# A change to a kernel

A Trainium2 kernel in raw Bass. Each change is traced through the code before it is run; then its result is given, and at the end why.

## The inputs

The reference program's inputs, by name, type and shape:

~~~text
x: float32 [6250, 256]
src: int32 [100000]
dst: int32 [100000]
edge_weight: float32 [100000]
L0_mix_W_qk: float32 [2, 256, 256]
L0_mix_b_qk: float32 [2, 256]
L0_mix_W_v: float32 [256, 256]
L0_mix_b_v: float32 [256]
L0_mix_gamma: float32 [256]
L0_mix_beta: float32 [256]
L0_ffn_gamma: float32 [256]
L0_ffn_beta: float32 [256]
L0_ffn_Wr: float32 [256, 8]
L0_ffn_br: float32 [8]
L0_ffn_W1: float32 [8, 256, 512]
L0_ffn_b1: float32 [8, 512]
L0_ffn_W2: float32 [8, 512, 256]
L0_ffn_b2: float32 [8, 256]
~~~

## The kernel

This version passes the check below. Parts that the changes do not touch are left out, as marked.

~~~python
from contextlib import ExitStack
import concourse.bass as bass
from concourse import mybir
F32 = mybir.dt.float32
BF16 = mybir.dt.bfloat16
I32 = mybir.dt.int32
U32 = mybir.dt.uint32
ALU = mybir.AluOpType
ACT = mybir.ActivationFunctionType
AX_X = mybir.AxisListType.X
P = 128
PI = 3.141592653589793
MAGIC = 12582912.0
TURN_HI = 6.28125
TURN_MID = 0.0019350051879882812
TURN_LO = 2.0 * PI - TURN_HI - TURN_MID
def gnn_layer(nc, x, src, dst, edge_weight, W_qk, b_qk, W_v, b_v, bn_gamma, bn_beta,
              gamma, beta, Wr, br, W1, b1, W2, b2, out):
    N, D = x.shape
    NE = src.shape[0]
    NX, _, H = W1.shape
    KB = D // P
    NT = (N + P - 1) // P
# ... lines 24 to 26 left out
    EP = 125
    EL = NE // EP
# ... lines 29 to 32 left out
    G = 4
# ... lines 34 to 37 left out
    GRP = 4 * P
# ... lines 39 to 45 left out
    DC = D + 2 * NX + 2
    AVG = D + 2 * NX
# ... lines 48 to 52 left out
    with ctx:
        def sb(name, shape, dt=F32):
            return ctx.enter_context(nc.sbuf_tensor(name, shape, dt))
# ... lines 56 to 90 left out
        prep = Carve(R3)
        i_f, j_f, g_i, g_j, cnt, incl, theta, turn = [prep(EL, parts=EP) for _ in range(8)]
        i_raw, j_raw = incl.bitcast(I32), cnt.bitcast(I32)
# ... lines 94 to 101 stand in the diff
        chunk = Carve(R1)
# ... lines 103 to 110 left out
        tb16 = chunk(G, dt=BF16)
# ... lines 112 to 132 left out
        wk, wv, Pacc, wq, wqT, bn = [soft(KB, D) for _ in range(6)]
        bvB = soft(D)
        addrow = Pacc.rearrange("p k d -> p (k d)")[:, 0:DC]
        addhi = Pacc.rearrange("p k d -> p (k d)")[:, DC:DC + DC // 2].bitcast(BF16)
        turned0 = soft(KB, D)
# ... lines 138 to 143 stand in the diff
        xm = [moe(DM) for _ in range(2)]
# ... lines 145 to 151 left out
        ident = sb("ident", [P, P])
        identb = sb("identb", [P, P], BF16)
        tri = sb("tri", [P, P])
        trib = sb("trib", [P, P], BF16)
        ones = sb("ones", [P, P])
# ... lines 157 to 166 left out
        seen = sb("seen", [P, 2, G])
        found = sb("found", [P, 3, G])
        Mrot = sb("Mrot", [P, KB, D])
        comb = sb("comb", [P, KB, DC])
        small = sb("small", [P, 16])
        bq_c = sb("bq_c", [P, KB])
        bk_c = sb("bk_c", [P, KB])
        bng_c = sb("bng_c", [P, KB])
        bnb_c = sb("bnb_c", [P, KB])
        gam_c = sb("gam_c", [P, KB])
        bet_c = sb("bet_c", [P, KB])
        wr_s = sb("wr_s", [P, KB, NX])
        wrg = sb("wrg", [P, KB, NX])
        add_c = sb("add_c", [P, KB])
        stdv = sb("stdv", [P, NT])
        brB = sb("brB", [P, NX])
        b1c = sb("b1c", [P, NX, H // P])
        addparts = sb("addparts", [96, DC], BF16)
# ... lines 185 to 195 left out
        ssum = sb("ssum", [P, KB])
        rsum = sb("rsum", [P, KB])
        n_groups_i = sb("n_groups_i", [1, 1], I32)
# ... lines 199 to 204 stand in the diff
        raw = sb("raw", [P, 2, 4, NX])
# ... lines 206 to 238 left out
        bank = [twin_banks[i // 2][:, 512 * (i % 2):512 * (i % 2) + 512] for i in range(8)]
# ... lines 240 to 243 left out
        TB, apV, misc = bank[4], bank[5], bank[7]
        apM = [bank[6][:, 0:D], bank[5][:, D:2 * D]]
        S = {}
        for n in ("const consts tables edges keys_loaded wload xld0a xld0b xld1 xld2 xld3 xld4 xld5 xld_tail sines cnt_ready poff_ready counts_own dve act pool pe recs_out ends_in "
                  "xn_ready xT_psum xT_done keys_psum ebias_ready exp_done exT_psum exT_done "
                  "mix_psum mix_acc LT_psum o1_psum W_done o2_psum Y_done Jt_own V_psum V_done M_psum M_done "
                  "blk_seen rows_in pos_seen recs_in sought_next found_own flds_own flds_ready TB_psum marks_ready Lready B_own B_ready GT_psum GT_done Rt_ready ST_ready Y_ready D_psum D_done "
                  "incl_out ends_out rec_out rstd_ready stats_own setup_dve ngroups combT_ok comb_pe comb_dve parts_own setup_own wrg_ok x2_psum x2_done "
                  "std_need squared std_done scl_ready z_ready msk_ready rank_psum slot_ready "
# ... lines 253 to 259 stand in the diff
            return nc.Fori(lo, hi, engines=bass.OrderedEngineSet([eng.engine]), head_slot={eng.engine: 0})
        def chain(eng, s):
            n = [0]
            def link(ins):
                n[0] += 1
                ins.then_inc(s, 1)
                eng.wait_ge(s, n[0])
            link.n = n
            return link
# ... lines 269 to 271 left out
        def settle(eng):
            eng.sem_inc(S["dve_settled"] if eng is nc.vector else S["pool_settled"], 1)
        def bcast_row(ap, n):
            return ap.rearrange("(a n) -> a n", a=1).broadcast_to([P, n])
        sub, v1, v2, v3, lim, isj, sg, twin, dj, tgt, oth, cs, co, csb, cob, single, lastw = [fld[:, i, :] for i in range(17)]
# ... lines 277 to 282 stand in the diff
            return v.rearrange("p (a d) -> p a d", a=1).broadcast_to([v.shape[0], nt, v.shape[1]])
        def half_of(q, h):
            return 2 * q - 1 + h if q else 0
        def group(q):
# ... lines 287 to 293 stand in the diff
        def _(sp):
# ... lines 295 to 297 left out
            for half, part in enumerate("ab"):
                sp.dma_start(x_all[:, 4 * half:4 * half + 4, :], xg_src[:, 4 * half:4 * half + 4, :]).then_inc(S["xld0" + part], 16)
# ... lines 300 to 308 left out
            for dstt, s in ((bq_c, b_qk[0]), (bng_c, bn_gamma), (bnb_c, bn_beta), (gam_c, gamma), (bet_c, beta)):
                with nc.allow_non_contiguous_dma(reason="one column of a small vector"):
                    sp.dma_start(dstt[:, :], s.rearrange("(k p) -> p k", p=P)).then_inc(S["wload"], 16)
            for dstt, s, n in ((bvB, b_v, D), (brB, br, NX)):
                sp.dma_start(dstt[:, :], bcast_row(s, n)).then_inc(S["wload"], 16)
            with nc.allow_non_contiguous_dma(reason="one column of a small vector"):
                sp.dma_start(b1c[:, :, :].rearrange("p e c -> p (e c)"), b1.rearrange("e (c p) -> p (e c)", p=P)).then_inc(S["b1_loaded"], 16)
            sp.wait_ge(S["recs_out"], 1)
            with nc.allow_non_contiguous_dma(reason="four words per partition"):
                sp.dma_start(ends_d, incl.rearrange("p (c l) -> p c l", l=BL)[:, :, BL - 1]).then_inc(S["ends_out"], 16)
            sp.dma_start(incl_out, incl[:, :]).then_inc(S["incl_out"], 16)
            sp.wait_ge(S["ends_out"], 16)
            sp.wait_ge(S["xn_ready"], 3)
            sp.dma_start(ends, ends_d.rearrange("a b -> (a b)").rearrange("(o n) -> o n", o=1).broadcast_to([P, NB])).then_inc(S["ends_in"], 16)
            sp.wait_ge(S["sines"], 2)
# ... lines 324 to 330 stand in the diff
                if e:
# ... lines 332 to 378 left out
        def _(pool):
# ... lines 380 to 407 left out
            link(nc.gpsimd.affine_select(out=tri[:, :], in_=tri[:, :], compare_op=ALU.is_ge, fill=1.0,
                                         base=0, pattern=[[-1, P]], channel_multiplier=1))
# ... lines 410 to 430 left out
            TSp(cnt, incl, -1.0, 2.0, ALU.mult, ALU.add).then_inc(S["cnt_ready"], 1)
# ... lines 432 to 435 left out
            link(TTp(g_j, i_f, j_f, ALU.subtract))
            link(TSp(rec[:, :, 7], g_j, 0.0, None, ALU.is_equal))
            part_turn = i_f
# ... lines 439 to 444 stand in the diff
            link(TSp(turn, theta, 0.0, None, ALU.max))
            link(TSp(part_turn, theta, 0.0, None, ALU.min))
# ... lines 447 to 456 stand in the diff
                settle(pool)
            def gather_blocks(k):
# ... lines 459 to 463 left out
                nc.gpsimd.tensor_copy(idx[:, 0, :], found[:, 1, :]).then_inc(S["idx_set"], 1)
                pool.wait_ge(S["idx_set"], k * 2 + 1)
                settle(pool)
                TSp(sought[:, :], sought[:, :], float(CAP * G), None, ALU.add).then_inc(S["sought_next"], 1)
# ... lines 468 to 485 left out
            def fields(k):
# ... lines 487 to 516 left out
                nc.gpsimd.tensor_copy(tb16, tgt).then_inc(S["flds_ready"], 1)
# ... lines 518 to 525 left out
            pool.wait_ge(S["xn_ready"], NG12 + 1)
            nc.gpsimd.memset(Bmat[:, :, :], 0.0)
            nc.gpsimd.memset(Jt[:, :, :], 0.0)
            nc.gpsimd.memset(keep[:, :, :], 1.0)
# ... lines 530 to 542 stand in the diff
                    out=send_d, out_offset=bass.IndirectOffsetOnAxis(ap=slot_all[0:r, t, c:c + 1], axis=0),
                    in_=row_all[0:r, t, :], in_offset=None).then_inc(S["next_sent" if c else "top_sent"], 16)
            for q in range(NG12 + 1):
# ... lines 546 to 596 left out
        def _(act):
# ... lines 598 to 602 left out
            def deviations(i):
                act.wait_ge(S["xstats_ok"], i + 1)
                t0, t1 = BATCH[i]
                nc.scalar.activation(stdv[:, t0:t1], mv[:, t0:t1, 1], ACT.Sqrt, bias=eps).then_inc(S["act"], 1)
            def norm_rows(q, b, W=GRP):
                nt, r = (W + P - 1) // P, W % P or P
                at_least(act, S["mix_psum"], q - 2)
                for t in range(nt):
                    tt = q * 4 + t
                    last = nc.scalar.activation(xng[b][0:r, t, :], x_all[0:r, bass.ds(tt, 1), :].rearrange("p a d -> p (a d)"), ACT.Identity,
                                                bias=nmr[0:r, bass.ds(tt, 1)], scale=rstd[0:r, bass.ds(tt, 1)])
                last.then_inc(S["xn_ready"], 1)
            def search(k, gs):
                at_least(act, S["sought_next"], k)
                for g in gs:
                    last = nc.scalar.activation(junk[:, g, :], ends, ACT.Sign, bias=sought[:, g:g + 1], scale=-1.0,
                                                accum_out=seen[:, 0, g:g + 1])
                if gs[-1] == G - 1:
                    last.then_inc(S["blk_seen"], 1)
            def search_in(k, gs):
                act.wait_ge(S["rows_in"], k * (16 * G) + 16 * G)
                for g in gs:
                    last = nc.scalar.activation(rows[:, g, :], rows[:, g, :], ACT.Sign, bias=sought_in[:, g:g + 1], scale=-1.0,
                                                accum_out=seen[:, 1, g:g + 1])
                if gs[-1] == G - 1:
                    last.then_inc(S["pos_seen"], 1)
            def turned_in(q, W=GRP):
                act.wait_ge(S["xT_psum"], q + 1)
                for kb in range(KB):
                    last = nc.scalar.activation(xnT[:, kb, bass.ds(q * GRP, W)], bank[kb][:, 0:W], ACT.Copy)
                last.then_inc(S["xT_done"], 1)
            def exps(q, W=GRP):
# ... lines 635 to 637 left out
                for kb in range(KB):
                    last = nc.scalar.activation(ex[:, kb, 0:W], bank[2 + kb][:, 0:W], ACT.Exp,
                                                bias=ebias[:, kb:kb + 1], accum_out=gsum[:, kb:kb + 1])
                last.then_inc(S["exp_done"], 1)
            def mix_step(q, b):
                norm_rows(q + 2, (b + 2) % 3, TAIL if isinstance(q, int) and q + 2 == NG12 else GRP)
                turned_in(q + 2, TAIL if isinstance(q, int) and q + 2 == NG12 else GRP)
# ... lines 645 to 669 stand in the diff
                if q == 4:
                    act.wait_ge(S["angles_ok"], 1)
# ... lines 672 to 686 stand in the diff
                act.wait_ge(S["V_psum"], k * G + (g + 1))
                nc.scalar.activation(Vs[:, :], apV[:, 0:D], ACT.Copy).then_inc(S["V_done"], 1)
            def moved_GT(k):
                for h in range(2):
                    act.wait_ge(S["GT_psum"], k * 2 + (h + 1))
                    nc.scalar.activation(GT[:, 2 * h:2 * h + 2, :], gb[h], ACT.Copy).then_inc(S["GT_done"], 1)
            def better(k, lv):
# ... lines 694 to 697 left out
                for hf in range(2):
                    act.wait_ge(S["o2_psum"], k * NEWT + (2 * lv + hf + 1))
                    nc.scalar.activation(into[0:P - d, 2 * hf:2 * hf + 2, d:P], o2[hf][0:P - d, :, d:P], ACT.Copy).then_inc(S["Y_done"], 1)
            def inverse_so_far(k):
                act.wait_ge(S["Y_done"], k * NEWT + (2 * LEVELS))
                nc.scalar.activation(Jt[:, :, :], Yt[:, :, :], ACT.Copy).then_inc(S["Jt_own"], 1)
            def last_writes(k):
                act.wait_ge(S["Rt_ready"], k + 1)
                act.wait_ge(S["M_psum"], k * (2 * G) + 2 * G)
# ... lines 707 to 714 stand in the diff
            with loop(act, 0, n) as k:
                moved_GT(k)
                search_in(k + 2, (0, 1))
# ... lines 718 to 727 left out
                apply_v(k, 3)
                better(k, 4)
                inverse_so_far(k)
# ... lines 731 to 738 stand in the diff
                dev = row_all[0:r, at:at + nt, DEV]
                for t in range(at, at + nt):
                    last = nc.scalar.activation(squares[0:r, t - at, :], row_all[0:r, t, 0:D], ACT.Square, bias=row_all[0:r, t, MEAN:MEAN + 1], scale=-1.0,
# ... lines 742 to 744 left out
                nc.scalar.activation(dev, dev, ACT.Sqrt, bias=eps_sq[0:r, :], scale=(1.0 + EPS) / D).then_inc(S["std_done"], 1)
# ... lines 746 to 762 left out
            def moe_in(i, b):
                act.wait_ge(S["xmT_psum"], i + 1)
                for kb in range(KB):
                    last = nc.scalar.activation(xmT[b][:, kb * P:(kb + 1) * P], bank[b][:, kb * P:(kb + 1) * P], ACT.Identity,
                                                bias=bet_c[:, kb:kb + 1], scale=gam_c[:, kb:kb + 1])
# ... lines 768 to 794 left out
        def _(dve):
            link = chain(dve, S["dve"])
            TT, TS, STT = nc.vector.tensor_tensor, nc.vector.tensor_scalar, nc.vector.scalar_tensor_tensor
# ... lines 798 to 800 left out
            def row_stats(loaded, lo, hi):
                dve.wait_ge(S[loaded], 16)
                for t in range(lo, hi):
                    last = nc.vector.bn_stats(stats[:, t, :], x_all[:, t, :])
                own(last)
                for t in range(lo, hi):
                    last = nc.vector.bn_aggr(mv[:, t, :], stats[:, t, :])
                return last
# ... lines 809 to 812 left out
            def scales(i):
                dve.wait_ge(S["act"], i + 1)
                t0, t1 = BATCH[i]
                own(nc.vector.reciprocal(rstd[:, t0:t1], stdv[:, t0:t1]))
# ... lines 817 to 826 stand in the diff
            base = link.n[0]
            PERM = 5
            def maxima(q, W=GRP):
# ... lines 830 to 836 left out
                TT(new_m[:, :], run_m[:, :], grp_m[:, :], ALU.max).then_inc(S["dve"], 1)
# ... lines 838 to 855 left out
            def weighted_sum(q):
                dve.wait_ge(S["mix_psum"], q + 1)
                for kb in range(KB):
                    last = STT(Pacc[:, kb, :], Pacc[:, kb, :], alpha2[:, kb:kb + 1], bank[6][:, kb * D:(kb + 1) * D],
                               ALU.mult, ALU.add)
                last.then_inc(S["mix_acc"], 1)
            def mix_step(q, b):
                const = isinstance(q, int)
                if not const or q > 0:
                    weighted_sum(q - 1)
                turned_exps(q, TAIL if const and q == NG12 else GRP)
                if not const or q + 1 <= NG12:
# ... lines 868 to 890 stand in the diff
                        mix_step(k * 3 + (b + 1), (b + 1) % 3)
            dve.wait_ge(S["counts_own"], 1)
            TS(small[0:1, 1:2], total[0:1, :], CAP * G / 2 - 0.5, 1.0 / (CAP * G), ALU.add, ALU.mult).then_inc(S["counts_own"], 1)
            dve.wait_ge(S["counts_own"], 2)
            TS(small[0:1, 1:2], small[0:1, 1:2], MAGIC, None, ALU.add).then_inc(S["counts_own"], 1)
            dve.wait_ge(S["counts_own"], 3)
            TS(small[0:1, 1:2], small[0:1, 1:2], -MAGIC, 1.0, ALU.add, ALU.max).then_inc(S["counts_own"], 1)
# ... lines 898 to 911 stand in the diff
                    last = STT(slotmask[:, g, :], col0[:, 0:P], lim[:, g:g + 1], col1[:, :], ALU.is_lt, ALU.mult)
                done(k, 1, last)
# ... lines 914 to 920 stand in the diff
# ... lines 921 to 938 left out
            def find_last(k):
                dve.wait_ge(S["D_psum"], k + 1)
                STT(lastw, misc[:, G * KB:G * KB + G], 0.0, single, ALU.is_equal, ALU.mult).then_inc(S["swap_ready"], 1)
# ... lines 942 to 951 left out
                nc.vector.tensor_copy(last16, lastw).then_inc(S["swapped"], 1)
# ... lines 953 to 967 left out
            def rows_read(k):
# ... lines 969 to 973 left out
                last.then_inc(S["B_ready"], 1)
            def apply_m(k, g):
                for kb in range(KB):
                    dve.wait_ge(S["M_psum"], k * (2 * G) + (2 * g + kb + 1))
                    last = STT(Mrot[:, kb, :], Mrot[:, kb, :], keep[:, g, kb:kb + 1], apM[kb], ALU.mult, ALU.add)
                last.then_inc(S["M_done"], 1)
            def kept(k):
                dve.wait_ge(S["M_done"], k * G + (G + 1))
# ... lines 982 to 1062 stand in the diff
                swap(k)
# ... lines 1064 to 1082 left out
                build_L(k1)
# ... lines 1084 to 1104 stand in the diff
            xl(nc.vector.memset(row_all[:, :, D:DM], 0.0))
# ... lines 1106 to 1275 left out
        def _(pe):
# ... lines 1277 to 1310 left out
            def mix_step(q, b):
                const = isinstance(q, int)
                turn_exps(q, TAIL if const and q == NG12 else GRP)
                if not const or q + 1 <= NG12:
                    keys(q + 1, TAIL if const and q + 1 == NG12 else GRP)
                if not const or q + 2 <= NG12:
                    turn_in(q + 2, (b + 2) % 3, TAIL if const and q + 2 == NG12 else GRP)
                weigh(q, b, TAIL if const and q == NG12 else GRP)
            turn_in(0, 0)
            pe.wait_ge(S["keys_loaded"], 32)
            keys(0)
# ... lines 1322 to 1343 stand in the diff
                pe.wait_ge(S["M_done"], k * G + (g + 1))
                pe.wait_ge(S["GT_done"], k * 2 + (g // 2 + 1))
                for kb in range(KB):
                    last = mm(apV[:, 0:D], GT[:, g, kb * P:(kb + 1) * P], Mrot[:, kb, :], start=(kb == 0), stop=(kb == KB - 1))
                last.then_inc(S["V_psum"], 1)
            def apply_m(k, g):
                pe.wait_ge(S["V_done"], k * G + (g + 1))
                if g == 0:
                    pe.wait_ge(S["GT_done"], k * 2 + 2)
                    pe.wait_ge(S["ST_ready"], k + 1)
                for rb in range(KB):
                    mm(apM[rb], STm[:, g, rb * P:(rb + 1) * P], Vs[:, :], start=True, stop=True).then_inc(S["M_psum"], 1)
            def turn_L(k):
                pe.wait_ge(S["Lready"], k + 1)
                for g in range(G):
                    last = tr(TB[:, g * P:(g + 1) * P], LmI[:, g, :], ident[:, :])
                last.then_inc(S["LT_psum"], 1)
# ... lines 1361 to 1392 left out
            def better(k, lv):
                for hf in range(2):
# ... lines 1395 to 1397 left out
                    d = reach(lv)
# ... lines 1399 to 1447 stand in the diff
                residual(k, 0)
# ... lines 1449 to 1468 left out
                count_later(k + 1)
# ... lines 1470 to 1489 stand in the diff
                j = half_of(q, h)
# ... lines 1491 to 1583 left out
~~~

## The check

Each version is built for the chip and then run in the instruction-level simulator with its race detector on. The run must end, and the outputs must be finite and agree with the reference within bounds. A version can fail by a data race, a semaphore race, a deadlock, NaN or inf, wrong values, a read of memory that it has not written, or a refusal by the build. The simulator fills memory that was never written with NaN and refuses most reads of bytes that still belong to an earlier tile.

## Change 1, to the kernel above

~~~diff
--- before.py
+++ after.py
@@ -94,8 +94,6 @@
         rec = prep(EL, REC, parts=EP)
         ex = prep(KB, GRP)
         exT = prep(4, D)
-        PT = prep(KB, D)
-        lam = prep(KB, D)
         stats = prep(NT, 6)
         w1s = R3[:, 0:NX * KB * H].rearrange("p (e k h) -> p e k h", e=NX, k=KB)
         w2s = R3[:, NX * KB * H:].rearrange("p (e k d) -> p e k d", e=NX, k=H // P)
@@ -138,6 +136,7 @@
         late = Carve(R4)
         xt = [late(4, D) for _ in range(2)]
         squares = late(4, D)
+        PT, lam = [squares[:, 2 * i:2 * i + 2, :] for i in range(2)]
         moe = Carve(R2)
         b2B = moe(NX, D)
         w1c = [moe(KB, H) for _ in range(2)]
@@ -199,6 +198,7 @@
         total = sb("total", [P, 1])
         poff = sb("poff", [P, 1])
         mvl = sb("mvl", [P, KB, 2])
+        lamstats = sb("lamstats", [P, KB, 6])
         csum = sb("csum", [P, KB])
         scl = sb("scl", [P, 2, 4])
         shift = sb("shift", [P, 2, 4])
@@ -253,7 +253,7 @@
                   "w_loaded bias_loaded ends_ready pads0 pads1 zeros_out entry_ready entry_psum tiles_ready top_sent next_sent gates_ok xt0 xt1 xm0 xm1 dest_ready back_own "
                   "xmT_psum xmT_done w1_own b1_loaded h_psum hT_done y_psum y_done ysc0 ysc1 "
                   "first0 first1 mixed u_done v_own t_done wexp_need wexp_done x_own r_own t_own "
-                  "scan_ok angles_ok xstats_ok pn_ok pT_ok lamstats_ok bn_ok dve_settled pool_settled idx_set empty_group swap_ready swapped").split():
+                  "scan_ok angles_ok xstats_ok pn_ok pT_ok lamstats_ok bn_ok hits_own M_ready comb_moved addrow_ok addparts_ok parts_made dve_settled pool_settled idx_set empty_group swap_ready swapped").split():
             S[n] = sem("s_" + n)
         block = ctx.enter_context(nc.Block())
         def loop(eng, lo, hi):
@@ -277,6 +277,8 @@
         posA, posB = pos[:, 0, :], pos[:, 1, :]
         c_t, c_o, c_cs, c_co, c_last = [cur[:, i, :] for i in range(5)]
         PERF = 7
+        def spread_into(k):
+            return misc if isinstance(k, int) else TB
         def reach(lv):
             return 2 << lv
         def over_tiles(v, nt):
@@ -287,7 +289,7 @@
             return (4, P) if q else (1, TAIL)
         def first_tile(q):
             return 4 * (q - 1) if q else FULL
-        BATCH = ((0, 4), (4, 8), (8, 24), (24, 40), (40, NT))
+        BATCH = ((0, 4), (4, 16), (16, 32), (32, NT))
         NG12 = FULL // 4
         xg_src = x[0:FULL * P, :].rearrange("(t p) d -> p t d", p=P)
         @block.sync
@@ -324,7 +326,7 @@
             sp.dma_start(rec_d.rearrange("(p l) r -> p (l r)", p=EP), rec.rearrange("p l r -> p (l r)")).then_inc(S["rec_out"], 16)
             sp.wait_ge(S["rec_out"], 16)
             sp.wait_ge(S["incl_out"], 16)
-            sp.wait_ge(S["bn_ok"], 1)
+            sp.wait_ge(S["mix_acc"], NG12 + 1)
             sp.wait_ge(S["recs_in"], 2 * 16 * G)
             sp.wait_ge(S["rows_in"], 3 * 16 * G)
             for e in range(NX):
@@ -439,6 +441,11 @@
             link(TSp(turn, theta, 1.0 / (2 * PI), MAGIC, ALU.mult, ALU.add))
             link(TSp(turn, turn, -MAGIC, None, ALU.add))
             for part in (TURN_HI, TURN_MID, TURN_LO):
+                if part == TURN_MID:
+                    pool.wait_ge(S["scan_ok"], 1)
+                    pool.wait_ge(S["poff_ready"], 1)
+                    link(TSp(incl, incl, poff[0:EP, :], None, ALU.add))
+                    TTp(rec[:, :, 5], incl, cnt, ALU.subtract).then_inc(S["recs_out"], 1)
                 link(TSp(part_turn, turn, -part, None, ALU.mult))
                 link(TTp(theta, theta, part_turn, ALU.add))
             link(TSp(theta, theta, 3.1415925, -3.1415925, ALU.min, ALU.max))
@@ -447,10 +454,6 @@
             link(TTp(turn, turn, part_turn, ALU.subtract))
             link(TSp(turn, turn, -1.0, PI / 2, ALU.mult, ALU.add))
             pool.sem_inc(S["angles_ok"], 1)
-            pool.wait_ge(S["scan_ok"], 1)
-            pool.wait_ge(S["poff_ready"], 1)
-            link(TSp(incl, incl, poff[0:EP, :], None, ALU.add))
-            TTp(rec[:, :, 5], incl, cnt, ALU.subtract).then_inc(S["recs_out"], 1)
             def found_by(k, i, last):
                 last.then_inc(S["found_own"], 1)
                 pool.wait_ge(S["found_own"], k * 4 + i)
@@ -530,13 +533,24 @@
             nc.gpsimd.tensor_copy(col0b, col0[:, :])
             nc.gpsimd.tensor_scalar(ident2, ident[:, :], 2.0, None, ALU.mult)
             nc.gpsimd.memset(STm[:, :, :], 0.0).then_inc(S["empty_group"], 1)
+            pool.wait_ge(S["empty_group"], 1)
+            pool.sem_inc(S["B_ready"], 1)
             gather_steps(1)
             gather_blocks(2)
-            pool.sem_inc(S["B_ready"], 1)
             with loop(pool, 0, n) as k:
                 fields(k + 1)
                 gather_steps(k + 2)
                 gather_blocks(k + 3)
+            pool.wait_ge(S["addrow_ok"], 1)
+            pl = chain(pool, S["addparts_ok"])
+            pl(nc.gpsimd.memset(addparts[:, :], 0.0))
+            for i in range(3):
+                part = addparts[32 * i:32 * i + 1, :]
+                pl(nc.gpsimd.tensor_copy(addhi, addrow))
+                pl(nc.gpsimd.tensor_copy(part, addhi[32 * i:32 * i + 1, :]))
+                if i < 2:
+                    pl(TTp(addrow, addrow, addhi, ALU.subtract))
+            pool.sem_inc(S["parts_made"], 1)
             def send_row(t, c):
                 r = P if t < FULL else TAIL
                 nc.gpsimd.indirect_dma_start(
@@ -645,25 +659,26 @@
             deviations(0)
             act.wait_ge(S["rstd_ready"], 1)
             norm_rows(0, 0)
+            turned_in(0)
             deviations(1)
-            turned_in(0)
             act.wait_ge(S["rstd_ready"], 2)
             norm_rows(1, 1)
             turned_in(1)
-            deviations(2)
             exps(0)
-            act.wait_ge(S["rstd_ready"], 3)
             mix_step(0, 0)
             exps(1)
             mix_step(1, 1)
+            deviations(2)
             exps(2)
+            act.wait_ge(S["rstd_ready"], 3)
             mix_step(2, 2)
-            deviations(3)
             exps(3)
             mix_step(3, 0)
-            deviations(4)
+            deviations(3)
             exps(4)
-            act.wait_ge(S["rstd_ready"], 5)
+            act.wait_ge(S["ends_in"], 16)
+            search(0, range(G))
+            act.wait_ge(S["rstd_ready"], 4)
             for q in range(4, NG12 - 1):
                 mix_step(q, q % 3)
                 exps(q + 1)
@@ -672,15 +687,14 @@
                     nc.scalar.activation(rec[:, :, 4], theta[:, :], ACT.Sin).then_inc(S["sines"], 1)
                     nc.scalar.activation(rec[:, :, 3], turn[:, :], ACT.Sin).then_inc(S["sines"], 1)
                 if q == 5:
-                    act.wait_ge(S["ends_in"], 16)
-                    search(0, range(G))
+                    search(1, range(G))
                 if q == 6:
-                    search(1, range(G))
-                if q == 7:
                     search_in(0, range(G))
+                if q == 8:
+                    search(2, range(G))
+                if q == 9:
+                    search_in(1, range(G))
             exps(NG12, TAIL)
-            act.wait_ge(S["lamstats_ok"], 1)
-            nc.scalar.activation(small[:, 4:6], small[:, 6:8], ACT.Sqrt, bias=eps).then_inc(S["act"], 1)
             act.wait_ge(S["ngroups"], 1)
             n = act.value_load(n_groups_i[0:1, 0:1], min_val=1, max_val=4 * NE)
             def apply_v(k, g):
@@ -707,8 +721,6 @@
                 for g in range(G):
                     last = nc.scalar.activation(STm[:, g, :], Rt[:, g, :], ACT.Copy, scale=c_last[:, g:g + 1])
                 last.then_inc(S["ST_ready"], 1)
-            search_in(1, range(G))
-            search(2, range(G))
             act.sem_inc(S["Y_done"], 2)
             act.wait_ge(S["empty_group"], 1)
             act.sem_inc(S["ST_ready"], 1)
@@ -731,8 +743,14 @@
                 last_writes(k)
                 better(k, 5)
             moved_GT(n)
-            for g in range(G):
-                apply_v(n, g)
+            apply_v(n, 0)
+            apply_v(n, 1)
+            act.wait_ge(S["lamstats_ok"], 1)
+            nc.scalar.activation(small[:, 4:6], small[:, 6:8], ACT.Sqrt, bias=eps).then_inc(S["act"], 1)
+            apply_v(n, 2)
+            apply_v(n, 3)
+            act.wait_ge(S["pe"], 5)
+            nc.scalar.activation(comb[:, :, 0:D], bank[0].rearrange("p (a b) -> p a b", a=KB), ACT.Copy).then_inc(S["comb_moved"], 1)
             def norms(q, nt=4, r=P):
                 act.wait_ge(S["std_need"], q + 1)
                 at = first_tile(q)
@@ -817,10 +835,9 @@
                 STT(nmr[:, t0:t1], mv[:, t0:t1, 0], -1.0, rstd[:, t0:t1], ALU.mult, ALU.mult).then_inc(S["rstd_ready"], 1)
             row_stats("xld0a", 0, 4).then_inc(S["xstats_ok"], 1)
             scales(0)
-            row_stats("xld0b", 4, 8).then_inc(S["xstats_ok"], 1)
-            row_stats("xld1", 8, 16)
+            row_stats("xld0b", 4, 8)
+            row_stats("xld1", 8, 16).then_inc(S["xstats_ok"], 1)
             scales(1)
-            row_stats("xld2", 16, 24).then_inc(S["xstats_ok"], 1)
             nc.vector.memset(run_m[:, :], -1e30)
             nc.vector.memset(ssum[:, :], 0.0)
             link(nc.vector.memset(Pacc, 0.0))
@@ -868,23 +885,23 @@
                     maxima(q + 1, TAIL if const and q + 1 == NG12 else GRP)
             dve.wait_ge(S["keys_loaded"], 32)
             maxima(0)
+            row_stats("xld2", 16, 24)
+            mix_step(0, 0)
+            row_stats("xld3", 24, 32).then_inc(S["xstats_ok"], 1)
+            mix_step(1, 1)
             scales(2)
-            mix_step(0, 0)
             dve.wait_ge(S["cnt_ready"], 1)
             nc.vector.tensor_tensor_scan(incl, ones[0:EP, 0:1].broadcast_to([EP, EL]), cnt, 0.0, ALU.mult, ALU.add)\
                 .then_inc(S["scan_ok"], 1)
-            row_stats("xld3", 24, 32)
-            mix_step(1, 1)
-            row_stats("xld4", 32, 40).then_inc(S["xstats_ok"], 1)
+            row_stats("xld4", 32, 40)
+            mix_step(2, 2)
             dve.wait_ge(S["pe"], 1)
             nc.vector.tensor_copy(poff[:, :], misc[:, 0:1]).then_inc(S["poff_ready"], 1)
             nc.vector.tensor_copy(total[:, :], misc[:, 1:2]).then_inc(S["counts_own"], 1)
-            mix_step(2, 2)
-            scales(3)
             row_stats("xld5", 40, 48)
             tail_stats().then_inc(S["xstats_ok"], 1)
             mix_step(3, 0)
-            scales(4)
+            scales(3)
             def mix_steps(lo, hi):
                 with loop(dve, lo, hi) as k:
                     for b in range(3):
@@ -898,14 +915,10 @@
             dve.wait_ge(S["counts_own"], 4)
             nc.vector.tensor_copy(n_groups_i[:, :], small[0:1, 1:2]).then_inc(S["ngroups"], 1)
             mix_steps(1, (NG12 - 3) // 3)
-            for q in range(NG12 - 2, NG12 + 1):
-                mix_step(q, q % 3)
-            weighted_sum(NG12)
-            base2 = base + PERM * (NG12 + 1)
             MASKS, HITS, LATEST, MARKS, PARTS, PER = 0, 1, 2, 3, 4, 4
             def done(k, i, ins):
-                ins.then_inc(S["dve"], 1)
-                dve.wait_ge(S["dve"], k * PER + (base2 + i))
+                ins.then_inc(S["hits_own"], 1)
+                dve.wait_ge(S["hits_own"], k * PER + i)
             def slot_masks(k):
                 dve.wait_ge(S["flds_ready"], k + 1)
                 for g in range(G):
@@ -914,7 +927,7 @@
             def find_hits(k, gs):
                 dve.wait_ge(S["TB_psum"], k + 1)
                 for g in gs:
-                    tb = TB[:, g * P:(g + 1) * P]
+                    tb = spread_into(k)[:, g * P:(g + 1) * P]
                     STT(hits[:, g, :], tb, tgt[:, g:g + 1], slotmask[:, g, :], ALU.is_equal, ALU.mult)
                     last = STT(hits[:, G + g, :], tb, oth[:, g:g + 1], slotmask[:, g, :], ALU.is_equal, ALU.mult)
                 if gs[-1] == G - 1:
@@ -982,81 +995,26 @@
                 TS(keep[:, :, :], misc[:, 0:G * KB].rearrange("p (g k) -> p g k", g=G), -1.0, 1.0, ALU.mult,
                    ALU.add).then_inc(S["D_done"], 1)
                 dve.wait_ge(S["D_done"], k + 1)
-            link = chain(dve, S["setup_dve"])
-            dve.wait_ge(S["wload"], 16 * 10)
+            mix_step(NG12 - 2, (NG12 - 2) % 3)
             for kb in range(KB):
-                last = TS(wrg[:, kb, :], wr_s[:, kb, :], gam_c[:, kb:kb + 1], None, ALU.mult)
-            last.then_inc(S["wrg_ok"], 1)
-            link(nc.vector.reciprocal(rsum[:, :], ssum[:, :]))
-            dve.wait_ge(S["mix_acc"], NG12 + 1)
-            for kb in range(KB):
-                last = TS(Pacc[:, kb, :], Pacc[:, kb, :], rsum[:, kb:kb + 1], None, ALU.mult)
-            link(last)
-            dve.sem_inc(S["pn_ok"], 1)
+                last = nc.vector.tensor_copy(Mrot[:, kb, kb * P:(kb + 1) * P], ident[:, :])
+            last.then_inc(S["M_ready"], 1)
             dve.wait_ge(S["xn_ready"], NG12 + 1)
             slot_masks(0)
-            dve.wait_ge(S["pe"], 2)
-            link(nc.vector.tensor_copy(PT, bank[0].rearrange("p (a b) -> p a b", a=KB)))
-            dve.sem_inc(S["pT_ok"], 1)
-            link(nc.vector.tensor_copy(wqT, bank[1].rearrange("p (a b) -> p a b", a=KB)))
             find_hits(0, range(G))
-            dve.wait_ge(S["pe"], 3)
-            for kb in range(KB):
-                last = TT(lam[:, kb, :], bank[2][:, kb * D:(kb + 1) * D], bvB[:, :], ALU.add)
-            link(last)
-            for kb in range(KB):
-                last = nc.vector.bn_stats(stats[:, kb, :], lam[:, kb, :])
-            link(last)
-            for kb in range(KB):
-                last = nc.vector.bn_aggr(mvl[:, kb, :], stats[:, kb, :])
-            link(last)
-            link(nc.vector.tensor_copy(small[:, 6:8], mvl[:, :, 1]))
-            dve.sem_inc(S["lamstats_ok"], 1)
+            mix_step(NG12 - 1, (NG12 - 1) % 3)
             find_latest(0)
-            dve.wait_ge(S["act"], 6)
-            link(nc.vector.reciprocal(small[:, 8:10], small[:, 4:6]))
-            link(TT(small[:, 8:10], small[:, 8:10], bng_c[:, :], ALU.mult))
-            for kb in range(KB):
-                last = TS(lam[:, kb, :], lam[:, kb, :], mvl[:, kb, 0:1], small[:, 8 + kb:9 + kb], ALU.subtract, ALU.mult)
-            link(last)
-            for kb in range(KB):
-                last = TS(bn[:, kb, :], lam[:, kb, :], bnb_c[:, kb:kb + 1], None, ALU.add)
-            link(last)
-            dve.sem_inc(S["bn_ok"], 1)
             mark_latest(0)
+            mix_step(NG12, NG12 % 3)
             other_part(0)
             build_L(0)
-            for kb in range(KB):
-                last = nc.vector.tensor_copy(Mrot[:, kb, kb * P:(kb + 1) * P], ident[:, :])
-            link(last)
+            weighted_sum(NG12)
+            dve.wait_ge(S["M_ready"], 1)
+            dve.wait_ge(S["mix_acc"], NG12 + 1)
             dve.sem_inc(S["M_done"], 1)
-            find_last(0)
-            pl = chain(dve, S["parts_own"])
-            pl(nc.vector.memset(addrow[:, D + NX:DC], 0.0))
-            pl(nc.vector.memset(comb[:, :, AVG:DC], 0.0))
-            pl(nc.vector.memset(addparts[:, :], 0.0))
-            dve.wait_ge(S["pe"], 4)
-            pl(nc.vector.tensor_copy(add_c[:, :], bank[3][:, 2 * NX:2 * NX + KB]))
-            for kb in range(KB):
-                last = STT(comb[:, kb, D + NX:AVG], bank[3][:, 0:NX], -1.0 / D, wrg[:, kb, :], ALU.mult, ALU.add)
-            pl(last)
-            dve.sem_inc(S["setup_own"], 1)
-            pl(TT(brB[:, :], bank[3][:, NX:2 * NX], brB[:, :], ALU.add))
-            nc.vector.tensor_copy(comb[:, :, 0:D], bank[0].rearrange("p (a b) -> p a b", a=KB))
-            pl(nc.vector.tensor_copy(turned0, bank[1].rearrange("p (a b) -> p a b", a=KB)))
-            pl(nc.vector.tensor_copy(addrow[:, 0:D], bank[2][:, 0:D]))
-            dve.wait_ge(S["pe"], 5)
-            pl(nc.vector.tensor_copy(addrow[:, D:D + NX], bank[7][:, 0:NX]))
             dve.wait_ge(S["empty_group"], 1)
             first_guess(0)
-            pl(nc.vector.tensor_reduce(addrow[:, AVG:AVG + 1], addrow[:, 0:D], AX_X, ALU.add))
-            pl(TS(addrow[:, AVG:AVG + 1], addrow[:, AVG:AVG + 1], 1.0 / D, None, ALU.mult))
-            for i in range(3):
-                part = addparts[32 * i:32 * i + 1, :]
-                pl(nc.vector.tensor_copy(addhi, addrow))
-                pl(nc.vector.tensor_copy(part, addhi[32 * i:32 * i + 1, :]))
-                if i < 2:
-                    pl(TT(addrow, addrow, addhi, ALU.subtract))
+            find_last(0)
             n = dve.value_load(n_groups_i[0:1, 0:1], min_val=1, max_val=4 * NE)
             with loop(dve, 0, n) as k:
                 k1 = k + 1
@@ -1084,21 +1042,77 @@
                 find_last(k1)
                 kept(k)
                 first_guess(k1)
-            for g in range(G):
-                apply_m(n, g)
+            link = chain(dve, S["setup_dve"])
+            dve.wait_ge(S["wload"], 16 * 10)
+            for kb in range(KB):
+                last = TS(wrg[:, kb, :], wr_s[:, kb, :], gam_c[:, kb:kb + 1], None, ALU.mult)
+            last.then_inc(S["wrg_ok"], 1)
+            link(nc.vector.reciprocal(rsum[:, :], ssum[:, :]))
+            dve.wait_ge(S["mix_acc"], NG12 + 1)
+            for kb in range(KB):
+                last = TS(Pacc[:, kb, :], Pacc[:, kb, :], rsum[:, kb:kb + 1], None, ALU.mult)
+            link(last)
+            dve.sem_inc(S["pn_ok"], 1)
+            pl = chain(dve, S["parts_own"])
+            pl(nc.vector.memset(comb[:, :, AVG:DC], 0.0))
+            dve.wait_ge(S["pe"], 2)
+            link(nc.vector.tensor_copy(PT, bank[0].rearrange("p (a b) -> p a b", a=KB)))
+            dve.sem_inc(S["pT_ok"], 1)
+            apply_m(n, 0)
+            link(nc.vector.tensor_copy(wqT, bank[1].rearrange("p (a b) -> p a b", a=KB)))
+            pl(nc.vector.memset(addrow[:, D + NX:DC], 0.0))
+            dve.wait_ge(S["pe"], 3)
+            for kb in range(KB):
+                last = TT(lam[:, kb, :], bank[2][:, kb * D:(kb + 1) * D], bvB[:, :], ALU.add)
+            link(last)
+            for kb in range(KB):
+                last = nc.vector.bn_stats(lamstats[:, kb, :], lam[:, kb, :])
+            link(last)
+            for kb in range(KB):
+                last = nc.vector.bn_aggr(mvl[:, kb, :], lamstats[:, kb, :])
+            link(last)
+            link(nc.vector.tensor_copy(small[:, 6:8], mvl[:, :, 1]))
+            dve.sem_inc(S["lamstats_ok"], 1)
+            apply_m(n, 1)
+            dve.wait_ge(S["act"], 5)
+            link(nc.vector.reciprocal(small[:, 8:10], small[:, 4:6]))
+            link(TT(small[:, 8:10], small[:, 8:10], bng_c[:, :], ALU.mult))
+            for kb in range(KB):
+                last = TS(lam[:, kb, :], lam[:, kb, :], mvl[:, kb, 0:1], small[:, 8 + kb:9 + kb], ALU.subtract, ALU.mult)
+            link(last)
+            for kb in range(KB):
+                last = TS(bn[:, kb, :], lam[:, kb, :], bnb_c[:, kb:kb + 1], None, ALU.add)
+            link(last)
+            dve.sem_inc(S["bn_ok"], 1)
+            apply_m(n, 2)
+            dve.wait_ge(S["pe"], 4)
+            pl(nc.vector.tensor_copy(add_c[:, :], bank[3][:, 2 * NX:2 * NX + KB]))
+            for kb in range(KB):
+                last = STT(comb[:, kb, D + NX:AVG], bank[3][:, 0:NX], -1.0 / D, wrg[:, kb, :], ALU.mult, ALU.add)
+            pl(last)
+            dve.sem_inc(S["setup_own"], 1)
+            pl(TT(brB[:, :], bank[3][:, NX:2 * NX], brB[:, :], ALU.add))
+            pl(nc.vector.tensor_copy(addrow[:, 0:D], bank[2][:, 0:D]))
+            pl(nc.vector.tensor_reduce(addrow[:, AVG:AVG + 1], addrow[:, 0:D], AX_X, ALU.add))
+            pl(TS(addrow[:, AVG:AVG + 1], addrow[:, AVG:AVG + 1], 1.0 / D, None, ALU.mult))
+            dve.wait_ge(S["pe"], 6)
+            nc.vector.tensor_copy(addrow[:, D:D + NX], bank[7][:, 0:NX]).then_inc(S["addrow_ok"], 1)
+            apply_m(n, 3)
             dve.wait_ge(S["recs_in"], n * (16 * G) + 2 * 16 * G)
             dve.wait_ge(S["rows_in"], n * (16 * G) + 3 * 16 * G)
             dve.wait_ge(S["Y_ready"], n + 1)
             dve.wait_ge(S["M_done"], n * G + (G + 1))
-            TT(turned0, turned0, Mrot[:, :, :], ALU.add).then_inc(S["combT_ok"], 1)
+            dve.wait_ge(S["pe"], 7)
+            TT(turned0, bank[1].rearrange("p (a b) -> p a b", a=KB), Mrot[:, :, :], ALU.add).then_inc(S["combT_ok"], 1)
             dve.wait_ge(S["comb_pe"], 1)
-            TT(comb[:, :, 0:D], comb[:, :, 0:D], bank[0].rearrange("p (a b) -> p a b", a=KB), ALU.add).then_inc(S["comb_dve"], 1)
+            dve.wait_ge(S["comb_moved"], 1)
+            TT(comb[:, :, 0:D], comb[:, :, 0:D], TB.rearrange("p (a b) -> p a b", a=KB), ALU.add).then_inc(S["comb_dve"], 1)
             dve.wait_ge(S["comb_dve"], 1)
             nc.vector.tensor_reduce(csum[:, :], comb[:, :, 0:D], AX_X, ALU.add).then_inc(S["comb_dve"], 1)
             dve.wait_ge(S["comb_dve"], 2)
             TS(comb[:, :, AVG], csum[:, :], 1.0 / D, None, ALU.mult)
             dve.wait_ge(S["comb_pe"], 2)
-            nc.vector.tensor_copy(comb[:, :, D:D + NX], bank[3][:, 0:KB * NX].rearrange("p (a e) -> p a e", a=KB)).then_inc(S["comb_dve"], 1)
+            nc.vector.tensor_copy(comb[:, :, D:D + NX], bank[6][:, 0:KB * NX].rearrange("p (a e) -> p a e", a=KB)).then_inc(S["comb_dve"], 1)
             nc.vector.memset(ohb[:, :, :], 0.0)
             nc.vector.memset(topd[:, :], 0.0)
             xl = chain(dve, S["x_own"])
@@ -1322,22 +1336,20 @@
             turn_in(1, 1)
             mix_step(0, 0)
             mix_step(1, 1)
+            mix_step(2, 2)
             pe.wait_ge(S["scan_ok"], 1)
             mm(misc[:, 0:1], tri[0:EP, :], incl[:, EL - 1:EL], start=True, stop=True)
             mm(misc[:, 1:2], ones[0:EP, :], incl[:, EL - 1:EL], start=True, stop=True).then_inc(S["pe"], 1)
-            mix_step(2, 2)
             mix_step(3, 0)
             def mix_steps(lo, hi):
                 with loop(pe, lo, hi) as k:
                     for b in range(3):
                         mix_step(k * 3 + (b + 1), (b + 1) % 3)
             mix_steps(1, (NG12 - 3) // 3)
-            for q in range(NG12 - 2, NG12 + 1):
-                mix_step(q, q % 3)
             def spread_targets(k):
                 pe.wait_ge(S["flds_ready"], k + 1)
                 for g in range(G):
-                    last = mm(TB[:, g * P:(g + 1) * P], tb16[:, g:g + 1].broadcast_to([P, P]), identb[:, :],
+                    last = mm(spread_into(k)[:, g * P:(g + 1) * P], tb16[:, g:g + 1].broadcast_to([P, P]), identb[:, :],
                               start=True, stop=True)
                 last.then_inc(S["TB_psum"], 1)
             def apply_v(k, g):
@@ -1399,49 +1411,12 @@
                     for g in (2 * hf, 2 * hf + 1):
                         last = mm(o2[hf][0:P - d, g % 2, d:P], Wc[:, g, 0:P - d], Yt[:, g, d:P], start=True, stop=True)
                     last.then_inc(S["o2_psum"], 1)
+            mix_step(NG12 - 2, (NG12 - 2) % 3)
             spread_targets(0)
-            pe.wait_ge(S["wload"], 16 * 10)
-            pe.wait_ge(S["pn_ok"], 1)
-            for src_, bk in ((Pacc, 0), (wq, 1)):
-                for a in range(KB):
-                    for b in range(KB):
-                        last = tr(bank[bk][:, b * D + a * P:b * D + (a + 1) * P], src_[:, a, b * P:(b + 1) * P], ident[:, :])
-            last.then_inc(S["pe"], 1)
-            pe.wait_ge(S["pT_ok"], 1)
-            for db in range(KB):
-                for kb in range(KB):
-                    last = mm(bank[2][:, db * D:(db + 1) * D], PT[:, kb, db * P:(db + 1) * P], wv[:, kb, :],
-                              start=(kb == 0), stop=(kb == KB - 1))
-            last.then_inc(S["pe"], 1)
-            pe.wait_ge(S["bn_ok"], 1)
-            pe.wait_ge(S["wrg_ok"], 1)
-            for kb in range(KB):
-                mm(bank[3][:, 0:NX], ones[:, :], wrg[:, kb, :], start=(kb == 0), stop=(kb == KB - 1))
-            for kb in range(KB):
-                mm(bank[3][:, NX:2 * NX], bet_c[:, kb:kb + 1].broadcast_to([P, P]), wr_s[:, kb, :], start=(kb == 0), stop=(kb == KB - 1))
-            for rb in range(KB):
-                for kb in range(KB):
-                    mm(bank[3][:, 2 * NX + rb:2 * NX + rb + 1], bn[:, kb, rb * P:(rb + 1) * P], bq_c[:, kb:kb + 1],
-                       start=(kb == 0), stop=(kb == KB - 1))
+            mix_step(NG12 - 1, (NG12 - 1) % 3)
+            mix_step(NG12, NG12 % 3)
+            turn_L(0)
             count_later(0)
-            turn_L(0)
-            for ib in range(KB):
-                for kb in range(KB):
-                    mm(bank[0][:, ib * D:(ib + 1) * D], wqT[:, kb, ib * P:(ib + 1) * P], bn[:, kb, :],
-                       start=(kb == 0), stop=(kb == KB - 1))
-            for rb in range(KB):
-                for kb in range(KB):
-                    mm(bank[1][:, rb * D:(rb + 1) * D], bn[:, kb, rb * P:(rb + 1) * P], wqT[:, kb, :],
-                       start=(kb == 0), stop=(kb == KB - 1))
-            for kb in range(KB):
-                last = mm(bank[2][:, 0:D], bq_c[:, kb:kb + 1].broadcast_to([P, P]), bn[:, kb, :],
-                          start=(kb == 0), stop=(kb == KB - 1))
-            last.then_inc(S["pe"], 1)
-            pe.wait_ge(S["setup_own"], 1)
-            for a in range(KB):
-                last = mm(bank[7][:, 0:NX], add_c[:, a:a + 1].broadcast_to([P, P]), comb[:, a, D + NX:AVG],
-                          start=(a == 0), stop=(a == KB - 1))
-            last.then_inc(S["pe"], 1)
             n = pe.value_load(n_groups_i[0:1, 0:1], min_val=1, max_val=4 * NE)
             with loop(pe, 0, n) as k:
                 transform(k)
@@ -1470,20 +1445,70 @@
                 better(k, 5)
                 turn_L(k + 1)
             transform(n)
-            for g in range(G):
-                apply_v(n, g)
-                apply_m(n, g)
+            pe.wait_ge(S["wload"], 16 * 10)
+            pe.wait_ge(S["pn_ok"], 1)
+            for src_, bk in ((Pacc, 0), (wq, 1)):
+                for a in range(KB):
+                    for b in range(KB):
+                        last = tr(bank[bk][:, b * D + a * P:b * D + (a + 1) * P], src_[:, a, b * P:(b + 1) * P], ident[:, :])
+            last.then_inc(S["pe"], 1)
+            apply_v(n, 0)
+            def values(db):
+                for kb in range(KB):
+                    last = mm(bank[2][:, db * D:(db + 1) * D], PT[:, kb, db * P:(db + 1) * P], wv[:, kb, :],
+                              start=(kb == 0), stop=(kb == KB - 1))
+                return last
+            pe.wait_ge(S["pT_ok"], 1)
+            values(0)
+            apply_m(n, 0)
+            values(1).then_inc(S["pe"], 1)
+            apply_v(n, 1)
+            pe.wait_ge(S["wrg_ok"], 1)
+            for kb in range(KB):
+                mm(bank[3][:, 0:NX], ones[:, :], wrg[:, kb, :], start=(kb == 0), stop=(kb == KB - 1))
+            for kb in range(KB):
+                mm(bank[3][:, NX:2 * NX], bet_c[:, kb:kb + 1].broadcast_to([P, P]), wr_s[:, kb, :], start=(kb == 0), stop=(kb == KB - 1))
+            apply_m(n, 1)
+            apply_v(n, 2)
+            apply_m(n, 2)
+            pe.wait_ge(S["bn_ok"], 1)
+            for rb in range(KB):
+                for kb in range(KB):
+                    mm(bank[3][:, 2 * NX + rb:2 * NX + rb + 1], bn[:, kb, rb * P:(rb + 1) * P], bq_c[:, kb:kb + 1],
+                       start=(kb == 0), stop=(kb == KB - 1))
+            for kb in range(KB):
+                last = mm(bank[2][:, 0:D], bq_c[:, kb:kb + 1].broadcast_to([P, P]), bn[:, kb, :],
+                          start=(kb == 0), stop=(kb == KB - 1))
+            last.then_inc(S["pe"], 1)
+            apply_v(n, 3)
+            for ib in range(KB):
+                for kb in range(KB):
+                    last = mm(bank[0][:, ib * D:(ib + 1) * D], wqT[:, kb, ib * P:(ib + 1) * P], bn[:, kb, :],
+                              start=(kb == 0), stop=(kb == KB - 1))
+            last.then_inc(S["pe"], 1)
+            pe.wait_ge(S["setup_own"], 1)
+            for a in range(KB):
+                last = mm(bank[7][:, 0:NX], add_c[:, a:a + 1].broadcast_to([P, P]), comb[:, a, D + NX:AVG],
+                          start=(a == 0), stop=(a == KB - 1))
+            last.then_inc(S["pe"], 1)
+            apply_m(n, 3)
+            for rb in range(KB):
+                for kb in range(KB):
+                    last = mm(bank[1][:, rb * D:(rb + 1) * D], bn[:, kb, rb * P:(rb + 1) * P], wqT[:, kb, :],
+                              start=(kb == 0), stop=(kb == KB - 1))
+            last.then_inc(S["pe"], 1)
             pe.wait_ge(S["M_done"], n * G + (G + 1))
             for a in range(KB):
                 for b in range(KB):
-                    last = tr(bank[0][:, b * D + a * P:b * D + (a + 1) * P], Mrot[:, a, b * P:(b + 1) * P], ident[:, :])
+                    last = tr(TB[:, b * D + a * P:b * D + (a + 1) * P], Mrot[:, a, b * P:(b + 1) * P], ident[:, :])
             last.then_inc(S["comb_pe"], 1)
             pe.wait_ge(S["combT_ok"], 1)
             for ib in range(KB):
                 for a in range(KB):
-                    last = mm(bank[3][:, ib * NX:(ib + 1) * NX], turned0[:, a, ib * P:(ib + 1) * P], comb[:, a, D + NX:AVG],
+                    last = mm(bank[6][:, ib * NX:(ib + 1) * NX], turned0[:, a, ib * P:(ib + 1) * P], comb[:, a, D + NX:AVG],
                               start=(a == 0), stop=(a == KB - 1))
             last.then_inc(S["comb_pe"], 1)
+            pe.wait_ge(S["parts_made"], 1)
             pe.wait_ge(S["comb_dve"], 3)
             def sum_pe(q, h):
                 nt, r = group(q)
~~~

### Trace

1. Hunks in order.
   - PT and lam leave R3 and become views of `squares` (R4). `lamstats` is new.
   - Six semaphores are added.
   - `spread_into` sends int k to misc (bank 7) and loop k to TB (bank 4).
   - BATCH has four entries.
   - SP's weight loads wait on `mix_acc` instead of `bn_ok`.
   - Pool: `recs_out` moves between two turn parts, the `B_ready` increment moves up, and the addparts split arrives after the loop.
   - ACT: deviations and searches are reordered, the Sqrt goes after the loop, and a comb copy of bank 0 is added.
   - DVE: statistics are reordered, `hits_own` replaces `dve` in `done`, group 0 interleaves with the last mix steps, and the setup goes after the loop.
   - PE: the same moves, with new `pe` values up to 7, tr(Mrot) into TB and the last product into bank 6.

2. Batches. `xstats_ok` is raised after xld0a, xld1, xld3 and the tail: four times. The bounds 4, 16, 32, NT match what is then in `mv`. `deviations(i)` waits i+1 and raises `act`; `scales(i)` waits that and raises `rstd_ready`. Rows: `norm_rows(1)` is tiles 4..7 under rstd_ready 2. `mix_step(1)` normalises group 3, tiles 12..15, still batch 1. `mix_step(2)` normalises group 4, tiles 16..19, after the wait for 3. `mix_step(6)` reaches tile 32, after the wait for 4. Every read of rstd is covered.

3. Does the early order deadlock? ACT needs xstats_ok 3 after its `mix_step(1, 1)`, and DVE raises it before its own. DVE's `scales(2)` waits act 3, reached once ACT has `turned_in(3)`, which needs PE's `turn_in(3)` in PE step 1. PE step 2 then needs exp_done 3; ACT issues `exps(2)` right after `deviations(2)`. DVE waits pe 1 after step 2, and PE raises it after step 2 from `scan_ok`, raised before DVE's step 2. No cycle.

4. Pool's early `recs_out`: it waits `scan_ok` and `poff_ready`, neither of which hangs on the angles. `rec[:, :, 5]`, incl and cnt are not touched by the remaining theta steps. SP publishes ends, and ACT waits `ends_in` after `exps(4)`. SP's ends load needs xn_ready 3, long reached. ACT's `angles_ok` wait comes only at q == 4. This chain is open-ended nowhere.

5. Are junk, rows or sought overlaying x tiles still unread by the earlier search? `search(0)` now runs after group 5 instead of group 7. Their carving is left out. So this stays a risk and not a finding.

6. Searches. xld5 ends at 48, so FULL is at least 48 and, with the tail apart, NG12 is 12; q runs 4..10. `search(2)` at q 8 needs sought_next 2, and `search_in(1)` at q 9 needs rows_in 128. Both come from `gather_blocks(1)`. Pool's printed block from the xn_ready 13 wait on holds only `gather_steps(1)` and `gather_blocks(2)`, so `gather_blocks(1)` precedes that wait. xn_ready 13 itself is raised in ACT step 10, after q 9. Order is possible.

7. Group 0 on DVE. After `mix_step(NG12 - 2)` DVE waits xn_ready 13; ACT's step 10 needs mix_psum 10, from PE weigh(9). PE then does `spread_targets(0)` into misc, and DVE `find_hits(0)` reads misc through the same helper. In the loops k+1 is a register expression, hence TB on both sides. TB may hold mixing data then, but misc is not written by the printed mixing lines. DVE's poff and total reads of misc are followed by its own wait counts_own 1 before later mix steps, and PE passes those steps before the spread. `count_later(0)` comes after DVE's `done` waits if it waits on the marks; its body is not printed.

8. `hits_own` counts from 0 with PER 4, and `done(k, 1, last)` is printed. A mix step in between no longer shifts the count, since it uses `dve`. PE's swap of `turn_L(0)` and `count_later(0)` matches DVE's `first_guess(0)` before `find_last(0)`. weighted_sum runs for q 0..12, so mix_acc reaches 13.

9. SP's weights overwrite R3: ex, exT, stats, rec and the eight arrays i_f to turn. `mix_acc` 13 follows PE's last weigh, and PT, lam and the lam statistics have left R3. sines, rec_out and incl_out are waited on. Safe. PT and lam land in `squares`; `late` takes 2·4·D + 4·D = 12·D words, exactly the three xng tiles of 4·D. That fits R4 being xng, dead after mixing, though its carving is unseen. ACT's later Squares follow DVE's `std_need`.

10. transform(n) fills gb, and then Pacc and wq go into banks 0 and 1 behind `wload` and `pn_ok`. Would gb be bank 0 or 1, ACT's `moved_GT(n)` would collide. gb's line is left out. Bank 2 is written after `apply_v(n, 0)` waited the first half, and bank 3 after `apply_m(n, 0)` waited GT_done 2n+2. No printed line shows a collision.

11. Tail handshakes. pe: 2 transposes, 3 values, 4 bq row, 5 bank 0, 6 bank 7, 7 bank 1. DVE: PT, pT_ok, apply_m 0, pe 3, lamstats_ok, apply_m 1, act 5, bn_ok, apply_m 2, pe 4, setup_own, pe 6, apply_m 3, pe 7. ACT: V 0, V 1, Sqrt (4 deviations + 1 = 5), V 2, V 3, pe 5. PE's order meets each: apply_v(n,2) needs M_done after apply_m 1, and pe 4 follows bn_ok, which does not need apply_m 2. No cycle.

12. Overwrites in the tail. Bank 0's second use follows pT_ok; bank 1's and bank 2's follow bn_ok, after the wqT and lam reads. addrow over Pacc is written after pe 2. Bank 7 after setup_own, past `find_last(n)`. TB after the last M_done; bank 6 after combT_ok. Matmul groups sharing banks 2 and 3 are closed one after another; the Trainium skill's PSUM page says `first_mm` clears bits, not data, so finished columns survive.

13. Pool's addparts: addrow's early pieces are chained, and the last copy raises `addrow_ok`. All operands are SBUF, as the skill's PSUM page demands of GpSimd. Each step is waited through `pl`, and PE waits `parts_made`. DVE does not write addrow again. comb: ACT writes 0:D, DVE other columns, and the sum waits `comb_moved`.

14. `B_ready` moved: Pool waits `empty_group` on its last memset first, and still raises it before `fields(1)`. Mrot's identity is written after step 10, and `M_ready` is waited before M_done; its zeroing is unseen.

15. Weighing: no printed line fails. The riskiest access is the write of banks 0 and 1 after transform(n); `pn_ok` orders it behind DVE's loop, while gb rests on unseen banks. Next is the earlier search. A pass is the more probable result; a data race would be the likeliest failure.

Verdict before the run: it passes the check (chance of passing: 70 in 100).

### Result

The version failed with a data race.

~~~text
RaceCondition: Serialization hazard (Pool instruction with Q7 core 2 reading SBUF partitions 32-47 then Pool instruction with Q7 core 0 reading SBUF partitions 32-47): the earlier instruction completes at semaphore $147 >= 1152 and engine Pool has only waited for $147 >= 1088 when the current instruction issues; two Q7 cores both reading, or both writing, the same 16 SBUF partitions at the same time can corrupt data and hang the Pool engine (seen on trn2 hardware). Make the Pool engine wait for the earlier instruction's completion before it issues the current one.
Earlier instruction:
I-875 :  PL DMACopy out=[dt.float32@R1_set+2324:[[12838, 128], [1, 8]]] in=[dt.float32@rec_d_set:[[8, 100000], [1, 8]], dt.uint32@R1_set+2463:[[12838, 128], [1, 1]], R[Pool_last_index_873]] queue=qPoolDynamic mode=Copy oob_is_err=True cce_op=AluOpType.bypass single_packet=False ant_dge_precooked=False  update:S[s_recs_in]+=16
Current instruction:
I-926 :  PL TensorCopy wait:S[s_addparts_ok]>=5 out=[dt.bfloat16@addparts_set+8768:[[274, 1], [1, 274]]] in=[dt.bfloat16@R4_set+451108:[[13824, 1], [1, 274]]]  update:S[s_addparts_ok]++1
~~~

## Trying a fix

Step 13 checked Pool's operands and `pl`, but not the gathers still open. The earlier instruction is the last gather from `rec_d`: its core 2 reads index partitions 32-47 and it ends at 1152; Pool has waited only for 1088, one gather of 16 * G = 64 less. The current one waits for `addparts_ok` 5: memset, two copies, subtract, copy. It is the i = 1 copy into `part`, starting at partition 32, so core 0 serves partition 32. Change 1 set this off by moving the split to Pool. `pl` does not cover the gathers. Pool needs the last `recs_in` count, n * 64 + 128, which is 1152 for n = 16. The last row gather likely has the same gap; its total is n * 64 + 192. Waiting on Pool before the split keeps the move.

~~~diff
--- before.py
+++ after.py
@@ -542,4 +542,6 @@
                 gather_steps(k + 2)
                 gather_blocks(k + 3)
+            pool.wait_ge(S["recs_in"], n * (16 * G) + 2 * 16 * G)
+            pool.wait_ge(S["rows_in"], n * (16 * G) + 3 * 16 * G)
             pool.wait_ge(S["addrow_ok"], 1)
             pl = chain(pool, S["addparts_ok"])
~~~

Both waits use the totals that DVE already waits for in its tail, so the gathers reach them and no new cycle arises. The copies at partitions 32 and 64 then start after every index read of the gathers. Left over is the end of the tail, which the run had not reached. A pass is likelier than not. Chance of passing: 77 in 100.

The patched version passed the check.

The pass confirms that Pool lacked a wait on the last gathers; the patched version was not run on a chip. "one gather of 16 * G = 64 less" is a batch: each gather adds 16. The patch cures the reported pair. The `rows_in` wait rests on a left-out issuing line and was not tested alone. No other printed place shows the same slip.

## Why change 1 failed

In a Pool compute instruction the Q7 cores are counted from the start partition of the operand, so a copy starting at 32 puts another core on rows that a gather's index read may still occupy; the message states that hazard. Before the change the split ran on the Vector engine, outside that rule.

The hazard is real on trn2. Whether this schedule would hit it is unclear: chained full-width Pool copies complete first, and the Trainium skill's trn2 tensor engine page calls GPSIMD strict FIFO per Q7.

The trace in hindsight. Step 13 went wrong. It checked that operands lie in SBUF, that "Each step is waited through `pl`" and that `parts_made` reaches PE. It did not look at the Pool instructions ahead of the split. The last trip's `gather_steps(k + 2)` and `gather_blocks(k + 3)` stand directly before it, and after the loop the one wait ahead of the split is on `addrow_ok`.

The printed code showed the gap. The Vector engine's `dve.wait_ge(S["recs_in"], n * (16 * G) + 2 * 16 * G)` stands after the copy that raises `addrow_ok`, so that semaphore carries no promise about the last gathers. `addparts[32 * i:32 * i + 1, :]` showed operands starting at 32 and 64.

Step 15 ranked banks 0 and 1 and the early search as the risks; the patched version keeps both as they were and passes. Its "no printed line fails" was false: the copy at partition 32 is printed, with no wait on the last gathers ahead of it. Its guess that a failure would be a data race fitted the class, not the cause.

To carry over. When work moves onto Pool behind gathers or other Pool instructions that may still be open, check that Pool has waited for their completion (for a gather, the full count) before any compute instruction whose start partition puts another Q7 core on the same 16 partitions, with both reading or both writing them.
